# A change to a kernel

A Trainium2 kernel in raw Bass. Each change is traced through the code before it is run; then its result is given, and at the end why.

## The inputs

From the reference program:

~~~python
kernel_name = 'mk_adj_preln_d2_adj_r2_7d0e90'
~~~

The reference program's inputs, by name, type and shape:

~~~text
x: float32 [16, 512, 128]
adj: float32 [512, 512]
L0_gnn_alpha_train: float32 [512]
L0_gnn_w: float32 [128, 128]
L0_gnn_d: float32 [128]
L0_gnn_fc_in_w: float32 [128, 128]
L0_gnn_fc_in_b: float32 [128]
L1_gnn_Wc: float32 [128, 128]
L1_gnn_bc: float32 [128]
L1_gnn_g1: float32 [128]
L1_gnn_be1: float32 [128]
L1_gnn_Wq: float32 [128, 128]
L1_gnn_Wk: float32 [128, 128]
L1_gnn_Wv: float32 [128, 128]
L1_gnn_Wo: float32 [128, 128]
L1_gnn_bo: float32 [128]
L1_gnn_g2: float32 [128]
L1_gnn_be2: float32 [128]
L1_gnn_W1: float32 [128, 256]
L1_gnn_b1: float32 [256]
L1_gnn_W2: float32 [256, 128]
L1_gnn_b2: float32 [128]
L1_gnn_g3: float32 [128]
L1_gnn_be3: float32 [128]
~~~

## The kernel

This version passes the check below. Parts that the changes do not touch are left out, as marked.

~~~python
from contextlib import ExitStack
from math import comb
import concourse.bass as bass
from concourse import mybir
F32 = mybir.dt.float32
F32R = mybir.dt.float32r
BF16 = mybir.dt.bfloat16
ALU = mybir.AluOpType
ACT = mybir.ActivationFunctionType
AX = mybir.AxisListType
BATCH, N, D = 16, 512, 128
P = 128
NT = N // P
# ... lines 14 to 24 left out
ROWS = 9
# ... lines 26 to 41 left out
def unrolled(body, last, first=0):
# ... lines 43 to 46 left out
PAIRS = BATCH // 2
# ... lines 48 to 62 left out
def two_layers(nc, x, adj, alpha, w, d, fc_w, fc_b, Wc, bc, g1, be1, Wq, Wk, Wv, Wo, bo, g2, be2, W1, b1, W2, b2,
               g3, be3, out):
    x_dram = x.rearrange("b (t p) d -> p b t d", p=P)
    out_dram = out.rearrange("b (t p) d -> p b t d", p=P)
    with ExitStack() as whole:
        def tensor(ctx, name, shape, dt=F32):
            return ctx.enter_context(nc.sbuf_tensor(name, shape, dt))
        def sem(name):
            return whole.enter_context(nc.semaphore(name))
        psum = [whole.enter_context(nc.psum_tensor(f"bank{i}", [P, N], F32)) for i in range(8)]
        waited = (sem("dve_waited"), sem("pool_waited"))
        y = tensor(whole, "y", [P, BATCH * N])
        with ExitStack() as early:
            adjT = tensor(early, "adjT", [P, NT, N])
        L_lo = tensor(whole, "L_lo", [P, NT, N], F32R)
        mask = tensor(whole, "mask", [P, NT, N], BF16)
        ident = tensor(whole, "ident", [P, P])
        ones = tensor(whole, "ones", [P, P])
        exponent = tensor(whole, "exponent", [P, NT])
        two_over_lam = tensor(whole, "two_over_lam", [P, 1])
        one = Shared()
        one.row_in = tensor(whole, "row_in", [1, ROWS, D])
        one.bc_all = tensor(whole, "bc_all", [P, ROWS, D])
        one.Wcs = tensor(whole, "W_c", [P, D])
        one.Wqs = tensor(whole, "W_q", [P, D])
        one.Wks = tensor(whole, "W_k", [P, D])
        one.Wvs = tensor(whole, "W_v", [P, D])
        one.Wos = tensor(whole, "W_o", [P, D])
        one.W1s = tensor(whole, "W1s", [P, HID])
        one.W2s = tensor(whole, "W2s", [P, HT, D])
        one.b1s = tensor(whole, "b1s", [P, HT])
        one.stats = tensor(whole, "stats_a", [P, NT, 6])
        one.mv = tensor(whole, "mv_a", [P, NT, 2])
        one.var_eps = tensor(whole, "ve_a", [P, NT])
        one.rstd = [tensor(whole, f"rstd_a{i}", [P, NT]) for i in range(2)]
        one.minus_one = tensor(whole, "minus_one", [P, NT])
        one.mean_rstd = tensor(whole, "mean_rstd_a", [P, NT])
        one.shift = [tensor(whole, f"shift_a{i}", [P, NT]) for i in range(2)]
        one.h = [tensor(whole, f"h{i}", [P, NT, D]) for i in range(2)]
        one.y, one.Lnorm, one.ident, one.exponent = y, adjT, ident, exponent
        one.dve_waited, one.pool_waited = waited
        one.L_lo = L_lo
        one.b_stats, one.b_mv = tensor(whole, "stats_b", [P, NT, 6]), tensor(whole, "mv_b", [P, NT, 2])
        one.b_var_eps, one.b_rstd = tensor(whole, "ve_b", [P, NT]), tensor(whole, "rstd_b", [P, NT])
        one.v = [tensor(whole, "v_0", [P, NT, D]), None]
        with ExitStack() as early:
            one.S = tensor(early, "S", [P, NT, N])
            one.Sq = [tensor(early, f"Sq{i}", [P, NT, N], F32R) for i in range(2)]
            one.B = tensor(early, "B", [P, GROUP, GROUP, D])
            one.powers = tensor(early, "powers", [P, STEPS + 1, D + 1])
            one.U_rows = tensor(early, "U_rows", [GROUP, N])
            one.w_in, one.fc_in, one.wT, one.dwT = (tensor(early, n, [P, D]) for n in ("w_in", "fc_in", "wT", "dwT"))
        one.q_parts, one.k_parts = (tensor(whole, n, [P, 2, N], F32R) for n in ("q_parts", "k_parts"))
        one.q_stack, one.k_stack = [None, None], [None, None]
        one.q_stack[0], one.k_stack[0] = (tensor(whole, f"{n}_stack0", [P, HEADS, N], F32R) for n in "qk")
        one.x1 = [tensor(whole, "x1_0", [P, NT, D]), None]
        one.x1T = tensor(whole, "x1T", [P, N])
        one.convT = tensor(whole, "convT", [P, N])
        one.z, one.z_std, one.z_gain, one.z_norm = (
            tensor(whole, n, [P, NT, D]) for n in ("z", "z_std", "z_gain", "z_norm"))
        one.bounce = [[nc.dram_tensor(f"bounce_{n}{i}", (2, P, N), F32, kind="Internal").ap() for i in range(2)]
                      for n in "qk"]
        one.rows_loaded = sem("rows_loaded")
        one.weights_loaded = sem("weights_loaded")
        one.mlp_loaded = sem("mlp_loaded")
        one.rows_spread = sem("rows_spread")
        one.rows_copied = sem("rows_copied")
        one.stats_ready = sem("a_stats")
        one.mv_ready = sem("a_mv")
        one.pool_step = sem("a_pool")
        one.scales = sem("a_scales")
        one.h_ready = sem("h_ready")
        one.conv_psum, one.conv_ready, one.z_psum, one.z_ready = (
            sem(n) for n in ("conv_psum", "conv_ready", "z_psum", "z_ready"))
        one.b_stats_ready, one.b_mv_ready, one.b_pool = sem("b_stats"), sem("b_mv"), sem("b_pool")
        one.z_std_ready, one.z_gain_ready, one.z_norm_ready, one.x1_ready, one.x1_bo_ready = (
            sem(n) for n in ("z_std_ready", "z_gain_ready", "z_norm_ready", "x1_ready", "x1_bo_ready"))
        one.x1T_psum, one.x1T_ready = sem("x1T_psum"), sem("x1T_ready")
        one.q_psum, one.q_hi_ready, one.q_lo_ready = sem("q_psum"), sem("q_hi_ready"), sem("q_lo_ready")
        one.k_psum, one.k_hi_ready, one.k_lo_ready = sem("k_psum"), sem("k_hi_ready"), sem("k_lo_ready")
        one.v_psum, one.v_copied = sem("v_psum"), sem("v_copied")
        one.q_written, one.k_written = ([sem(f"{n}_written{i}") for i in range(2)] for n in "qk")
        one.stacked = [sem(f"stacked{i}") for i in range(2)]
# ... lines 146 to 166 left out
def normalise(act, one, b, s, t):
# ... lines 168 to 170 left out
    act.activation(one.h[s][:, t, :], one.y[:, bass.ds(b * N + t * D, D)], ACT.Relu,
# ... lines 172 to 174 left out
def flat(t):
    return t[:, :, :].rearrange("p t d -> p (t d)")
def products(left, right):
    (left_hi, left_lo), (right_hi, right_lo) = left, right
    return (left_hi, right_hi), (left_hi, right_lo), (left_lo, right_hi)
def conv(pe, one, bank, b, s, k):
    pe.wait_ge(one.h_ready, NT * b + k + 1)
    last = pe.matmul(bank[:, :], one.h[s][:, k, :], one.Lnorm[:, k, :], start=k == 0, stop=k == NT - 1)
    if k == NT - 1:
        last.then_inc(one.conv_psum, 1)
def conv_out(act, one, bank, b):
    act.wait_ge(one.conv_psum, b + 1)
    act.activation(one.convT[:, :], bank[:, :], ACT.Copy).then_inc(one.conv_ready, 1)
def conv_weights(pe, one, bank, b):
    pe.wait_ge(one.conv_ready, b + 1)
    for t in range(NT):
        last = pe.matmul(bank[:, t * D:(t + 1) * D], one.convT[:, t * P:(t + 1) * P], one.Wcs[:, :],
                         start=True, stop=True)
    last.then_inc(one.z_psum, 1)
def z_out(dve, one, bank, b):
    dve.wait_ge(one.z_psum, b + 1)
    at_least(dve, one.z_std_ready, b)
    dve.tensor_tensor(out=one.z[:, :, :], in0=bank[:, :].rearrange("p (t d) -> p t d", d=D),
                      in1=all_tiles(one, BC), op=ALU.add).then_inc(one.z_ready, 1)
def moments(dve, b, source, stats, stats_sem, mv, mv_sem, used_sem, used, dve_waited):
    at_least(dve, mv_sem, b)
    for t in range(NT):
        last = dve.bn_stats(stats[:, t, :], source(t))
# ... lines 203 to 207 left out
        last = dve.bn_aggr(mv[:, t, :], stats[:, t, :])
    last.then_inc(mv_sem, 1)
def y_moments(dve, one, b):
    moments(dve, b, lambda t: one.y[:, bass.ds(b * N + t * D, D)], one.stats, one.stats_ready, one.mv, one.mv_ready,
# ... lines 212 to 216 left out
def standardise(dve, out, source, mv, rstd, done):
    for t in range(NT):
        last = dve.tensor_scalar(out[:, t, :], source[:, t, :], mv[:, t, 0:1], rstd[:, t:t + 1],
                                 ALU.subtract, ALU.mult)
# ... lines 221 to 236 left out
def residual(dve, one, b, s):
    dve.wait_ge(one.z_norm_ready, b + 1)
    at_least(dve, one.x1T_psum, b - 1)
    at_least(dve, one.x1_bo_ready, b - 1)
    dve.scalar_tensor_tensor(out=flat(one.x1[s]), in0=flat(one.z_norm), scalar=0.0, in1=flat(one.h[s]),
                             op0=ALU.max, op1=ALU.add).then_inc(one.x1_ready, 1)
def x1_transpose(pe, one, bank, b, s):
    pe.wait_ge(one.x1_ready, b + 1)
    for t in range(NT):
        last = pe.transpose(bank[:, t * P:(t + 1) * P], one.x1[s][:, t, :], one.ident[:, :])
    last.then_inc(one.x1T_psum, 1)
def x1T_out(act, one, bank, b):
    act.wait_ge(one.x1T_psum, b + 1)
    at_least(act, one.v_psum, b)
    act.activation(one.x1T[:, :], bank[:, :], ACT.Copy).then_inc(one.x1T_ready, 1)
def k_product(pe, one, bank, b):
    pe.wait_ge(one.x1T_ready, b + 1)
    pe.matmul(bank[:, :], one.Wks[:, :], one.x1T[:, :], start=True, stop=True).then_inc(one.k_psum, 1)
def q_product(pe, one, bank, b):
    pe.matmul(bank[:, :], one.Wqs[:, :], one.x1T[:, :], start=True, stop=True).then_inc(one.q_psum, 1)
def v_product(pe, one, bank, b):
    for t in range(NT):
        last = pe.matmul(bank[:, t * D:(t + 1) * D], one.x1T[:, t * P:(t + 1) * P], one.Wvs[:, :],
                         start=True, stop=True)
    last.then_inc(one.v_psum, 1)
def k_hi_out(act, one, bank, b, s, half):
    act.wait_ge(one.k_psum, b + 1)
    if not (isinstance(b, int) and b == 0):
        act.wait_ge(one.k_written[1 - s], 16 * (half + s))
    act.activation(one.k_parts[:, 0, :], bank[:, :], ACT.Copy).then_inc(one.k_hi_ready, 1)
def q_hi_out(act, one, bank, b, s, half):
    act.wait_ge(one.q_psum, b + 1)
    if not (isinstance(b, int) and b == 0):
        act.wait_ge(one.q_written[1 - s], 16 * (half + s))
    act.activation(one.q_parts[:, 0, :], bank[:, :], ACT.Copy, scale=-float(HD) ** -0.5).then_inc(one.q_hi_ready, 1)
def k_lo_out(dve, one, bank, b):
    dve.wait_ge(one.k_hi_ready, b + 1)
    dve.tensor_tensor(out=one.k_parts[:, 1, :], in0=bank[:, :], in1=one.k_parts[:, 0, :].bitcast(F32),
                      op=ALU.subtract).then_inc(one.k_lo_ready, 1)
def q_lo_out(dve, one, bank, b):
    dve.wait_ge(one.q_hi_ready, b + 1)
    dve.scalar_tensor_tensor(out=one.q_parts[:, 1, :], in0=bank[:, :], scalar=-float(HD) ** -0.5,
                             in1=one.q_parts[:, 0, :].bitcast(F32), op0=ALU.mult,
                             op1=ALU.subtract).then_inc(one.q_lo_ready, 1)
def v_out(act, one, bank, b, s):
    act.wait_ge(one.v_psum, b + 1)
    act.activation(flat(one.v[s]), bank[:, :], ACT.Copy).then_inc(one.v_copied, 1)
def stack(sp, one, b, s, half):
    both = ((one.k_stack, one.k_lo_ready, one.k_parts, one.k_written, (0, 1, 0, 1)),
            (one.q_stack, one.q_lo_ready, one.q_parts, one.q_written, (0, 0, 1, 1)))
    for n, (_, ready, parts_of, written, _) in enumerate(both):
# ... lines 288 to 290 left out
    for n, (tile, _, _, written, part_of) in enumerate(both):
        sp.wait_ge(written[s], 16 * (half + 1))
# ... lines 293 to 296 left out
def layer0(nc, whole, tensor, sem, psum, x_dram, adj, alpha, w, d, fc_w, fc_b, rows, weights, mlp, one,
           y, adjT, mask, ident, ones, exponent, two_over_lam, waited):
    dve_waited, pool_waited = waited
    with ExitStack() as ctx:
        def sb(name, shape, dt=F32):
            return tensor(ctx, name, shape, dt)
# ... lines 303 to 315 left out
        B_parts = [sb(f"B_{part}", [P, GROUP, GROUP, D], F32R) for part in ("hi", "lo")]
# ... lines 317 to 321 left out
        S, Sq = one.S, one.Sq
# ... lines 323 to 346 left out
        x0_parts = [sb(f"x0_{part}", [P, NT, D], F32R) for part in ("hi", "lo")]
        halves = sb("halves", [P, 10, N], F32R)
        T_parts = [[halves[:, 2 * m + part, :] for part in range(2)] for m in range(GROUP)]
        Pn_parts = (halves[:, 0:NT, :], halves[:, NT:2 * NT, :])
        pair_parts = [halves[:, 6 + 2 * part:8 + 2 * part, :].rearrange("p t (k s d) -> p (t k) s d", k=2, s=2)
                      for part in range(2)]
        C1 = sb("C1", [P, NT, 2, D])
        C2 = sb("C2", [P, NT, D])
        A, Pn, PT = (y[:, i * NT * N:(i + 1) * NT * N].rearrange("p (t n) -> p t n", n=N) for i in range(3))
        PT_parts, P2T_parts, P3T_parts = (tuple(sb(f"{n}_{part}", [P, NT, N], F32R) for part in ("hi", "lo"))
# ... lines 357 to 399 left out
        T_hi_ready, T_lo_ready = ([sem(f"T{m}_{part}_ready") for m in range(GROUP)] for part in ("hi", "lo"))
# ... lines 401 to 421 left out
        with nc.Block() as block:
            @block.sync
            def _(sp):
# ... lines 425 to 427 left out
                def load_layer1_weights():
                    for n, row in enumerate(rows):
                        sp.dma_start(one.row_in[:, n, :], row.rearrange("(o d) -> o d", o=1)
                                     ).then_inc(one.rows_loaded, 16)
                    for tile, source in zip((one.Wcs, one.Wqs, one.Wks, one.Wvs, one.Wos), weights):
                        sp.dma_start(tile[:, :], source).then_inc(one.weights_loaded, 16)
# ... lines 434 to 438 left out
                def load_x(b, s, half):
# ... lines 440 to 449 left out
            def _(pool):
# ... lines 451 to 473 left out
                def x_and_bias(b, s):
                    pool.wait_ge(bias_ready, NT)
                    pool.wait_ge(x0_ready, b + 1)
                    pool.tensor_tensor(out=y[:, bass.ds(b * N, N)].rearrange("p (t d) -> p t d", d=D),
# ... lines 478 to 494 left out
                for mt in range(NT):
                    pool.wait_ge(Pn_hi_ready, mt + 1)
                    pool.tensor_tensor(out=Pn_parts[1][:, mt, :], in0=Pn[:, mt, :],
                                       in1=Pn_parts[0][:, mt, :].bitcast(F32), op=ALU.subtract
# ... lines 499 to 508 left out
            def _(pe):
# ... lines 510 to 526 left out
                def node_power(mt, parts, psum_sem):
                    for k in range(NT):
                        for n, (left, right) in enumerate(products(Pn_parts, parts)):
# ... lines 530 to 567 left out
                pe.wait_ge(one.rows_loaded, 16 * ROWS)
                row_flat = one.row_in[:, :, :].rearrange("o r d -> o (r d)")
                for c in range(3):
                    if c == 2:
                        pe.wait_ge(U_ready, GROUP)
                    cols = min(N, ROWS * D - c * N)
                    pe.matmul(psum[4 + c][:, 0:cols], ones[0:1, :], row_flat[:, c * N:c * N + cols], start=True,
# ... lines 575 to 612 left out
                def node_product(bank, power_parts):
                    for k in range(NT):
                        for n, (x, p) in enumerate(products(x0_parts, power_parts)):
                            last = pe.matmul(bank[:, :], x[:, k, :], p[:, k, :], start=k == 0 and n == 0,
                                             stop=k == NT - 1 and n == 2)
                    return last
                def pair_product(nt):
                    for k in range(NT):
                        for n, (power, c) in enumerate(products(P3T_parts, pair_parts)):
# ... lines 622 to 639 left out
                def feature_products(b, nt):
                    at_least(pe, C_ready, NT * b + nt - 1)
                    for m in range(GROUP):
                        if nt == 0:
                            pe.wait_ge(T_lo_ready[m], b + 1)
                        for n, (x, c) in enumerate(products(T_parts[m], B_parts)):
# ... lines 646 to 649 left out
                def early(p, place):
# ... lines 651 to 662 left out
                    if step == (0, "Y0_1"):
                        pe.wait_ge(one.weights_loaded, 16 * 5)
# ... lines 665 to 678 left out
                    if step == (1, "Y1_0"):
                        k_product(pe, one, SQ_BANK, 0)
                    if step == (1, "T2a"):
                        pe.wait_ge(one.k_lo_ready, 1)
                        q_product(pe, one, SQ_BANK, 0)
# ... lines 684 to 686 left out
                def pair(p):
# ... lines 688 to 691 left out
                    enters, leaves = within(p, 0, PAIRS - 1), within(p, 1, PAIRS)
                    first = p == 0
                    if enters:
# ... lines 695 to 708 left out
                    if enters:
# ... lines 710 to 720 left out
                    if enters:
# ... lines 722 to 738 left out
            def _(act):
# ... lines 740 to 746 left out
                for mt in range(NT):
                    act.wait_ge(adjT_psum, mt + 1)
                    act.activation(adjT[:, mt, :], psum[mt][:, :], ACT.Copy).then_inc(adjT_ready, 1)
                for mt in range(NT):
                    act.wait_ge(P_ready, NT + mt + 1)
                    act.activation(Pn_parts[0][:, mt, :], Pn[:, mt, :], ACT.Copy).then_inc(Pn_hi_ready, 1)
                for mt in range(NT):
                    act.wait_ge(PT_psum, mt + 1)
                    act.activation(PT_parts[0][:, mt, :], psum[mt][:, :], ACT.Copy).then_inc(PT_hi_ready, 1)
                def enter(b, s):
# ... lines 757 to 765 left out
                    act.activation(x0_parts[0][:, :, :], x0[:, :, :], ACT.Copy).then_inc(x0_hi_ready, 1)
                for mt in range(NT):
# ... lines 768 to 770 left out
                    act.activation(P2T_parts[0][:, mt, :], psum[mt][:, :], ACT.Copy).then_inc(PT_hi_ready, 1)
                act.wait_ge(B_step, STEPS + 1 + n_B)
                act.activation(B_parts[0][:, :, :, :], B[:, :, :, :], ACT.Copy).then_inc(B_hi_ready, 1)
                for mt in range(NT):
                    act.wait_ge(P3_psum, mt + 1)
                    act.activation(P3T_parts[0][:, mt, :], psum[mt][:, :], ACT.Copy).then_inc(PT_hi_ready, 1)
                def T_hi(m, b):
                    act.wait_ge(T_psum[m], b + 1)
                    act.activation(T_parts[m][0], psum[4 + m][:, :], ACT.Copy).then_inc(T_hi_ready[m], 1)
# ... lines 780 to 788 left out
                def C2_hi(b, s):
                    act.wait_ge(C_ready, NT * (b + 1))
                    at_least(act, Y0_psum, b - s)
                    act.activation(pair_parts[0][:, :, s, :], C2[:, :, :], ACT.Copy).then_inc(C2_hi_ready, 1)
                def Y1_hi(p, half):
                    if half == 0:
                        act.wait_ge(Y1_psum, 2 * p)
                    act.wait_ge(Y1_ready, 2 * p - 1 + half)
                    act.activation(pair_parts[0][:, 2 * half:2 * half + 2, :, :], C1[:, 2 * half:2 * half + 2, :, :],
                                   ACT.Copy).then_inc(Y1_hi_ready, 1)
                def pair(p):
                    a, b = 2 * p, 2 * p + 1
                    enters, leaves = within(p, 0, PAIRS - 1), within(p, 1, PAIRS)
# ... lines 802 to 804 left out
                    if enters:
# ... lines 806 to 821 left out
                    if enters:
                        T_hi(2, a)
                    square_out(p, "T2a")
                    if enters:
# ... lines 826 to 836 left out
                    if enters:
# ... lines 838 to 843 left out
                    if enters:
# ... lines 845 to 856 left out
            def _(dve):
# ... lines 858 to 863 left out
                def turned_lo(mt, parts, count):
                    dve.wait_ge(PT_hi_ready, count)
                    dve.tensor_tensor(out=parts[1][:, mt, :], in0=psum[mt][:, :],
                                      in1=parts[0][:, mt, :].bitcast(F32), op=ALU.subtract).then_inc(PT_lo_ready, 1)
# ... lines 868 to 921 left out
                def x_moments(b, s, half):
                    dve.wait_ge(x_loaded[s], 16 * (half + 1))
# ... lines 924 to 952 left out
                dve.tensor_scalar(shift[:, :], SQ_BANK[:, 0:1], 0.5 / N, TINY, ALU.mult,
# ... lines 954 to 964 left out
                for c in range(3):
                    cols = min(N, ROWS * D - c * N)
                    dve.wait_ge(one.rows_spread, c + 1)
                    dve.tensor_copy(one.bc_all[:, :, :].rearrange("p r d -> p (r d)")[:, c * N:c * N + cols],
# ... lines 969 to 977 left out
                def x0_lo(b):
                    dve.wait_ge(x0_hi_ready, b + 1)
                    dve.tensor_tensor(out=x0_parts[1][:, :, :], in0=x0[:, :, :],
                                      in1=x0_parts[0][:, :, :].bitcast(F32), op=ALU.subtract
                                      ).then_inc(x0_lo_ready, 1)
                def T_lo(m, b):
                    dve.wait_ge(T_hi_ready[m], b + 1)
                    dve.tensor_tensor(out=T_parts[m][1], in0=psum[4 + m][:, :],
                                      in1=T_parts[m][0].bitcast(F32), op=ALU.subtract
                                      ).then_inc(T_lo_ready[m], 1)
                def C_out(b, s, nt):
# ... lines 989 to 991 left out
                    x_tile = y[:, bass.ds(b * N + nt * D, D)]
# ... lines 993 to 997 left out
                def C2_lo(b, s):
                    dve.wait_ge(C2_hi_ready, b + 1)
                    dve.tensor_tensor(out=pair_parts[1][:, :, s, :], in0=C2[:, :, :],
                                      in1=pair_parts[0][:, :, s, :].bitcast(F32), op=ALU.subtract
                                      ).then_inc(C2_lo_ready, 1)
                def Y1_sum(p, half):
                    dve.wait_ge(Y1_psum, 2 * p - 1 + half)
                    own = C1[:, 2 * half:2 * half + 2, :, :].rearrange("p t s d -> p (t s d)")
                    dve.tensor_tensor(out=own, in0=psum[2 + half][:, :], in1=own, op=ALU.add).then_inc(Y1_ready, 1)
                def Y1_lo(p, half):
                    dve.wait_ge(Y1_hi_ready, 2 * p - 1 + half)
                    dve.tensor_tensor(out=pair_parts[1][:, 2 * half:2 * half + 2, :, :],
                                      in0=C1[:, 2 * half:2 * half + 2, :, :],
                                      in1=pair_parts[0][:, 2 * half:2 * half + 2, :, :].bitcast(F32),
                                      op=ALU.subtract).then_inc(Y1_lo_ready, 1)
                def y_out(p, half):
                    dve.wait_ge(Y0_psum, 2 * p - 1 + half)
                    own = y[:, bass.ds((2 * p - 2) * N, 2 * N)].rearrange("p (s t d) -> p s t d", s=2, t=NT)
                    own = own[:, :, 2 * half:2 * half + 2, :]
                    dve.tensor_tensor(out=own, in0=psum[2 + half][:, :].rearrange("p (t s d) -> p s t d", t=2, s=2),
                                      in1=own, op=ALU.add).then_inc(y_ready, 1)
                def early(p, at):
# ... lines 1020 to 1032 left out
                    if step == (0, "lam"):
# ... lines 1034 to 1049 left out
                        for t in range(NT):
                            own = adjT[:, t, t * P:(t + 1) * P]
                            dve.tensor_tensor(out=own, in0=own, in1=ident[:, :], op=ALU.subtract).then_inc(lam_step, 1)
# ... lines 1053 to 1070 left out
                def trace_out(p, place):
# ... lines 1072 to 1079 left out
                    if q in SHIFTED:
                        dve.scalar_tensor_tensor(out=mean_power[:, :], in0=trace[:, :], scalar=1.0 / N,
# ... lines 1082 to 1103 left out
                def trace_parts(p, place):
                    squaring = squaring_at(p, place)
                    if squaring and squaring[2] == NT - 1:
                        q, s, _ = squaring
# ... lines 1108 to 1117 left out
                def pair(p):
                    a, b = 2 * p, 2 * p + 1
                    enters, leaves = within(p, 0, PAIRS - 1), within(p, 1, PAIRS)
# ... lines 1121 to 1124 left out
                    if enters:
                        T_lo(0, a)
                    early(p, "z1_std")
                    if enters:
# ... lines 1129 to 1131 left out
                    if enters:
# ... lines 1133 to 1143 left out
                    if enters:
# ... lines 1145 to 1151 left out
                    if enters:
# ... lines 1153 to 1157 left out
                    if enters:
# ... lines 1159 to 1179 left out
                                early(p, "z1")
                def bias_rows_out():
                    dve.wait_ge(setup_psum, bias_turned)
                    dve.tensor_copy(U_rows[:, :], psum[1][0:GROUP, :]).then_inc(rows_ready, 1)
                    dve.tensor_copy(beta_rows[:, :], psum[2][0:GROUP, 0:GROUP * D]).then_inc(rows_ready, 1)
                def bias_out():
                    for nt in range(NT):
                        dve.wait_ge(bias_psum, nt + 1)
                        dve.tensor_copy(bias[:, nt, :, :].rearrange("p i d -> p (i d)"), psum[nt][:, 0:GROUP * D]
                                        ).then_inc(bias_ready, 1)
                x0_lo(0)
                for mt in range(NT):
                    turned_lo(mt, P3T_parts, 2 * NT + mt + 1)
                dve.wait_ge(B_hi_ready, 1)
                dve.tensor_tensor(out=B_parts[1][:, :, :, :], in0=B[:, :, :, :],
# ... lines 1195 to 1201 stand in the diff
AT_RINV, AT_SPREAD, AT_SPREAD_OUT, AT_O, AT_PROJ, AT_Z2 = 0, 3, 4, 8, 11, 12
AT_Z2_MOMENTS, AT_Z2_STD = 3, 5
TURN_LAG = 3
VALUES_LAG = 7
VALUES_STEP = 2
DVE_COPIES = (0, 7, 11, 13, 15)
AT_TRANSPOSE, AT_PRODUCTS = ((BATCH, 6), (BATCH, 9)), ((BATCH + 1, 2), (BATCH + 1, 5))
AT_W1_HI, AT_X2T_HI = (BATCH, 4), ((BATCH, 7), (BATCH, 10), (BATCH + 1, 3), (BATCH + 1, 6))
AT_HIDDEN = ((BATCH + 1, 2), (BATCH + 1, 5))
AT_W1_LO, AT_SPLIT_B2 = (BATCH, 5), (BATCH - 1, 11)
AT_X2T_LO = ((BATCH, 8), (BATCH, 11), (BATCH + 1, 3), (BATCH + 1, 8), (BATCH + 2, 3))
AT_Z3 = ((BATCH + 1, 10), (BATCH + 2, 4))
AT_L_HI, AT_L_LO = (1, 1), (1, 2)
RING = 4
TURNED = 8
# ... lines 1217 to 1220 left out
def layer1(nc, whole, tensor, sem, psum, one, out_dram, y, mask, ident, exponent, waited):
    dve_waited, pool_waited = waited
    x2 = tensor(whole, "x2", [P, BATCH * N])
    bc_all = one.bc_all
    Wos, W1s, W2s, b1s = one.Wos, one.W1s, one.W2s, one.b1s
    x2T = tuple((t[:, 0, :], t[:, 1, :]) for t in (one.q_parts, one.k_parts))
    W1_parts = tuple(one.q_stack[0][:, part, 0:HID] for part in range(2))
    gelu = ((flat(one.h[0]), flat(one.h[1])), (flat(one.z_gain), flat(one.z_norm)))
    W1_hi_ready, W1_lo_ready, x2T_psum, x2T_hi_ready, x2T_lo_ready, hid_psum, gelu_ready, mlp_psum, z3_ready = (
        sem(n) for n in ("W1_hi_ready", "W1_lo_ready", "x2T_psum", "x2T_hi_ready", "x2T_lo_ready", "hid_psum",
                         "gelu_ready", "mlp_psum", "z3_ready"))
    def x2_bank(b):
        return psum[4] if b < 2 else psum[b % 2]
    def transpose(pe, b):
# ... lines 1235 to 1243 left out
        bank = x2_bank(b)
        for t in range(NT):
            last = pe.transpose(bank[:, t * P:(t + 1) * P], x2[:, b * N + t * D:b * N + (t + 1) * D], ident[:, :])
# ... lines 1247 to 1249 left out
    def first_product(pe, b):
# ... lines 1251 to 1258 left out
        for j in range(HT):
            if b >= 2:
                pe.wait_ge(gelu_ready, HT * (b - 2) + j + 1)
            for n, (w, x) in enumerate(products(W1_parts, x2T[b % 2])):
# ... lines 1263 to 1291 left out
    def transposed_hi(act, b):
        act.wait_ge(x2T_psum, b + 1)
        if b < 2:
            act.wait_ge((one.q_written[1], one.k_written[1])[b], 16 * (BATCH // 2))
        act.activation(x2T[b % 2][0], x2_bank(b)[:, :], ACT.Copy).then_inc(x2T_hi_ready, 1)
    def transposed_lo(dve, b):
        dve.wait_ge(x2T_hi_ready, b + 1)
        dve.tensor_tensor(out=x2T[b % 2][1], in0=x2_bank(b)[:, :], in1=x2T[b % 2][0].bitcast(F32),
                          op=ALU.subtract).then_inc(x2T_lo_ready, 1)
# ... lines 1301 to 1314 left out
    def z3_moments(dve, b):
        dve.wait_ge(mlp_psum, b + 1)
        at_least(dve, z3_std_ready, b - 1)
        dve.tensor_tensor(out=z3[b % 2][:, :], in0=psum[6 + b % 2][:, :], in1=x2[:, b * N:(b + 1) * N],
# ... lines 1319 to 1340 left out
    def scales_3(pool, b):
# ... lines 1342 to 1344 left out
        pool.tensor_tensor(out=y_be3[b % 2][:, :, :], in0=y[:, b * N:(b + 1) * N].rearrange("p (t d) -> p t d", d=D),
# ... lines 1346 to 1354 left out
    def split_b2(dve):
        row = one.bc_all[0:2, B2:B2 + 1, :].broadcast_to([2, NT, D])
        dve.wait_ge(one.z_psum, BATCH)
        dve.tensor_scalar(ones_parts, ident[0:2, :], 0.0, 1.0, ALU.mult, ALU.add).then_inc(b2_step, 1)
        dve.tensor_copy(b2_hi[:, :, :], row).then_inc(b2_step, 1)
        dve.wait_ge(b2_step, 2)
        dve.tensor_tensor(out=b2_rest[0], in0=row, in1=b2_hi[:, :, :].bitcast(F32),
                          op=ALU.subtract).then_inc(b2_step, 1)
        dve.wait_ge(b2_step, 3)
        dve.tensor_scalar(b2_rest[1], b2_rest[0], ident[0:2, 1:2], None, ALU.mult).then_inc(b2_step, 1)
        dve.wait_ge(b2_step, 4)
        dve.scalar_tensor_tensor(out=b2_parts[:, :, :], in0=b2_hi[:, :, :].bitcast(F32), scalar=ident[0:2, 0:1],
                                 in1=b2_rest[1], op0=ALU.mult, op1=ALU.add).then_inc(b2_step, 1)
    with ExitStack() as ctx:
        def sb(name, shape, dt=F32):
            return tensor(ctx, name, shape, dt)
# ... lines 1371 to 1376 stand in the diff
        one.q_stack[1], one.k_stack[1] = (sb(f"{n}_stack1", [P, HEADS, N], F32R) for n in "qk")
        q_stack, k_stack, v = one.q_stack, one.k_stack, one.v
        prob = [sb(f"prob{i}", [P, N]) for i in range(RING)]
        low = sb("low", [P, TURNED])
        probT = [sb(f"probT{i}", [P, NT, P]) for i in range(TURNED)]
# ... lines 1382 to 1393 stand in the diff
            sem(n) for n in ("z2_std_ready", "z2_gain_ready", "sums_inv_ready"))
        x1_ready, x1_bo_ready, x1T_ready, q_lo_ready, k_lo_ready, v_copied, stacked = (
            one.x1_ready, one.x1_bo_ready, one.x1T_ready, one.q_lo_ready, one.k_lo_ready, one.v_copied, one.stacked)
        scores_psum, masked, exp_done, turned_psum = (
            sem(n) for n in ("scores_psum", "masked", "exp_done", "turned_psum"))
        copied_act, copied_dve = sem("copied_act"), sem("copied_dve")
        o_psum, rinv_ready, spread_psum, spread_ready, oT_ready = (
            sem(n) for n in ("o_psum", "rinv_ready", "spread_psum", "spread_ready", "oT_ready"))
        proj_psum, z2_ready, c_stats, c_mv, c_pool, x2_ready = (
            sem(n) for n in ("proj_psum", "z2_ready", "c_stats", "c_mv", "c_pool", "x2_ready"))
        z3, z3_std = prob[0:2], prob[2:4]
        y_be3, result, z3_gain = probT[0:2], probT[2:4], probT[4]
        stats3, mv3 = sb("stats3", [P, NT, 6]), [sb(f"mv3{i}", [P, NT, 2]) for i in range(2)]
        ve3, mean_rstd3 = one.var_eps, one.mean_rstd
        rstd3, shift3 = ([sb(f"{n}{i}", [P, NT]) for i in range(2)] for n in ("rstd3", "shift3"))
        ones_parts, b2_parts, b2_hi = L_parts[0][0:2, 0, 0:P], h_parts[0][0:2, :, :], h_parts[1][0:2, :, :]
# ... lines 1410 to 1414 left out
        A_BANK, B_BANK = psum[4], psum[5]
        STACK_DMAS = 2 * STACKS * 16
        def parts(r):
# ... lines 1418 to 1420 left out
        def proj_bank(e):
            return B_BANK if e < BATCH - 1 else psum[7]
# ... lines 1423 to 1425 left out
        with nc.Block() as block:
            @block.sync
            def _(sp):
                unrolled(lambda b, s, half: stack(sp, one, b, s, half), BATCH, first=1)
# ... lines 1430 to 1436 left out
            def _(pool):
                def split_h(b, s):
# ... lines 1439 to 1443 left out
                    pool.tensor_tensor(out=h_parts[1][:, :, :], in0=one.h[s][:, :, :],
                                       in1=h_parts[0][:, :, :].bitcast(F32), op=ALU.subtract
# ... lines 1446 to 1452 left out
                def add_bo(b, s):
                    pool.wait_ge(x1_ready, b + 1)
                    at_least(pool, z2_ready, b - 1)
                    pool.tensor_tensor(out=x1_bo[s][:, :, :], in0=x1[s][:, :, :], in1=all_tiles(one, BO),
                                       op=ALU.add).then_inc(x1_bo_ready, 1)
                def round_(r, s, half):
                    enters, attends, leaves = parts(r)
# ... lines 1460 to 1463 left out
                    e = r - 3
                    if within(r, 3, BATCH + 2):
                        inverse_root(pool, e, mv_c, c_mv, ve_c, rstd_c, c_pool, z2_std_ready, e, exponent, pool_waited)
                        pool.wait_ge(z2_std_ready, e + 1)
                        pool.tensor_tensor(out=z2_gain[:, :, :], in0=z2_std[:, :, :], in1=all_tiles(one, G2),
                                           op=ALU.mult).then_inc(z2_gain_ready, 1)
                        pool.wait_ge(z2_gain_ready, e + 1)
                        pool.tensor_tensor(out=x2[:, bass.ds(e * N, N)].rearrange("p (t d) -> p t d", d=D),
                                           in0=z2_gain[:, :, :], in1=all_tiles(one, BE2), op=ALU.add
                                           ).then_inc(x2_ready, 1)
                    if within(r, 0, BATCH - 3):
                        h_scales(pool, one, r + 2, s)
                    if enters:
                        add_bo(r, s)
                    if within(r, 0, BATCH - 2):
# ... lines 1479 to 1484 stand in the diff
                round_(BATCH + 2, 0, BATCH // 2 + 1)
                for b in range(1, BATCH):
                    scales_3(pool, b)
            @block.tensor
            def _(pe):
                def scores(a, s, u, half):
                    if u == 0:
                        pe.wait_ge(stacked[s], STACK_DMAS * half)
                    at_least(pe, masked, UNITS * a + u - 1)
# ... lines 1494 to 1499 stand in the diff
                        pass
                    elif u < 2:
                        copy_wait(pe, batch - 1, u - 2 + UNITS)
                    else:
                        copy_wait(pe, batch, u - 2)
                    for mt in range(NT):
                        last = pe.transpose(psum[2 + u % 2][:, mt * P:(mt + 1) * P],
                                            prob[u % RING][:, mt * P:(mt + 1) * P], ident[:, :])
                    last.then_inc(turned_psum, 1)
                def values(batch, s, t, first):
                    if first == 0:
                        tile_units = range(HEADS * t, HEADS * (t + 1))
                        for by_dve in (False, True):
                            mine = [u for u in tile_units if (u in DVE_COPIES) == by_dve]
                            if mine:
# ... lines 1515 to 1527 left out
                def round_(r, s, half):
                    enters, attends, leaves = parts(r)
                    a, e = r - 1, r - 2
                    for u in range(UNITS):
                        if u >= TURN_LAG and attends:
                            turn(a, u - TURN_LAG)
                        if u < TURN_LAG and leaves:
                            turn(e, u - TURN_LAG + UNITS)
                        if u + 1 < UNITS and attends:
                            scores(a, 1 - s, u + 1, half + s)
                        if u + 1 == UNITS and enters:
                            scores(r, s, 0, half + 1)
                        if u == AT_X1T and enters:
                            x1_transpose(pe, one, A_BANK, r, s)
                        if u == AT_SPREAD and leaves:
                            pe.wait_ge(rinv_ready, e + 1)
                            pe.wait_ge(v_copied, min(r, BATCH))
                            bank = spread_bank(r)
                            for t in range(NT):
                                last = pe.transpose(bank[:, t * P:(t + 1) * P], rinv[:, t * P:(t + 1) * P],
                                                    ident[:, :])
# ... lines 1549 to 1557 stand in the diff
                                pe.wait_ge(h_lo_ready, r)
                                pe.wait_ge(L_lo_ready, 1)
                            k = u - AT_CONV
                            for n, (h_part, L_part) in enumerate(products(h_parts, L_parts)):
                                last = pe.matmul(A_BANK[:, :], h_part[:, k, :], L_part[:, k, :],
                                                 start=k == 0 and n == 0, stop=k == NT - 1 and n == 2)
                            if k == NT - 1:
                                last.then_inc(one.conv_psum, 1)
                        if u == AT_PROJ and leaves:
                            pe.wait_ge(oT_ready, e + 1)
                            for t in range(NT):
                                last = pe.matmul(proj_bank(e)[:, t * D:(t + 1) * D], oT[:, t * P:(t + 1) * P],
                                                 Wos[:, :], start=True, stop=True)
                            last.then_inc(proj_psum, 1)
                        if u == AT_Z and within(r, 0, BATCH - 2):
                            conv_weights(pe, one, A_BANK, r + 1)
                        if u == AT_V and enters:
# ... lines 1575 to 1590 left out
            def _(act):
                def copy_turned(batch, u):
                    act.wait_ge(turned_psum, UNITS * batch + u + 1)
                    act.activation(probT[u % TURNED][:, :, :].rearrange("p t n -> p (t n)"), psum[2 + u % 2][:, :],
                                   ACT.Copy).then_inc(copied_act, 1)
                def round_(r, s, half):
                    enters, attends, leaves = parts(r)
                    a, e = r - 1, r - 2
                    for u in range(UNITS):
                        if attends:
                            if u == 0:
                                at_least(act, sums_inv_ready, a - 1)
                            act.wait_ge(masked, UNITS * a + u + 1)
                            act.activation(prob[u % RING][:, :], prob[u % RING][:, :], ACT.Exp,
                                           bias=low[:, u % TURNED:u % TURNED + 1], scale=-1.0,
                                           accum_out=row_sums[1 - s][:, u:u + 1]).then_inc(exp_done, 1)
                        if (r, u) == AT_L_HI:
                            act.activation(L_parts[0][:, :, :], one.Lnorm[:, :, :], ACT.Copy).then_inc(L_hi_ready, 1)
                        x = (u - TURN_LAG) % UNITS
                        if x not in DVE_COPIES:
                            if u < TURN_LAG and leaves:
                                copy_turned(e, x)
# ... lines 1613 to 1618 stand in the diff
                        if u == AT_Q_HI and enters:
                            q_hi_out(act, one, A_BANK, r, s, half)
                        if u in AT_H and within(r, 0, BATCH - 3):
                            normalise(act, one, r + 2, s, AT_H.index(u))
                        if u == 0 and within(r, 2, BATCH - 2):
                            normalise(act, one, r + 1, 1 - s, NT - 1)
                        if u == AT_V_OUT and enters:
                            v_out(act, one, B_BANK, r, s)
                        if u == AT_SPREAD_OUT and leaves:
                            act.wait_ge(spread_psum, e + 1)
                            at_least(act, oT_ready, e)
                            act.activation(spread[:, :], spread_bank(r)[:, :], ACT.Copy).then_inc(spread_ready, 1)
                        if u == AT_CONV_OUT and within(r, 0, BATCH - 2):
                            conv_out(act, one, A_BANK, r + 1)
                        if (r, u) == AT_W1_HI:
                            act.wait_ge(one.mlp_loaded, 16 * 3)
                            act.wait_ge(scores_psum, UNITS * (BATCH - 1))
                            act.activation(W1_parts[0], W1s[:, :], ACT.Copy).then_inc(W1_hi_ready, 1)
# ... lines 1637 to 1648 left out
            def _(dve):
# ... lines 1650 to 1653 left out
                def round_(r, s, half):
                    enters, attends, leaves = parts(r)
                    a, e = r - 1, r - 2
                    finishes = within(r, 3, BATCH + 2)
                    for u in range(UNITS):
# ... lines 1659 to 1665 left out
                        if (r, u) == AT_L_LO:
                            dve.wait_ge(L_hi_ready, 1)
                            dve.tensor_tensor(out=L_parts[1][:, :, :], in0=one.Lnorm[:, :, :],
                                              in1=L_parts[0][:, :, :].bitcast(F32), op=ALU.subtract).then_inc(L_lo_ready, 1)
                        x = (u - TURN_LAG) % UNITS
                        if x in DVE_COPIES:
                            if u < TURN_LAG and leaves:
                                copy_turned(e, x)
                            if u >= TURN_LAG and attends:
                                copy_turned(a, x)
                        if u == AT_X1 and enters:
                            residual(dve, one, r, s)
                        if u == AT_Y_MOMENTS and within(r, 0, BATCH - 3):
                            y_moments(dve, one, r + 2)
                        if u == AT_RINV and leaves:
# ... lines 1681 to 1686 stand in the diff
                            q_lo_out(dve, one, A_BANK, r)
                        if u == AT_O and leaves:
                            dve.wait_ge(o_psum, NT * (e + 1))
                            dve.wait_ge(spread_ready, e + 1)
                            at_least(dve, proj_psum, e)
                            dve.tensor_tensor(out=oT[:, :], in0=psum[6 + s][:, :], in1=spread[:, :],
                                              op=ALU.mult).then_inc(oT_ready, 1)
                        if u == AT_Z_OUT and within(r, 0, BATCH - 2):
                            z_out(dve, one, A_BANK, r + 1)
                        if u == AT_Z2 and leaves:
# ... lines 1697 to 1703 stand in the diff
                        if u == AT_Z2_MOMENTS and finishes:
                            f = r - 3
                            dve.wait_ge(z2_ready, f + 1)
                            moments(dve, f, lambda t: z2[:, t, :], stats_c, c_stats, mv_c, c_mv, z2_std_ready, f,
                                    dve_waited)
                        if u == AT_Z_STD and within(r, 0, BATCH - 2):
                            z_standard(dve, one, r + 1)
                        if u == AT_Z2_STD and finishes:
                            dve.wait_ge(c_pool, 2 * f + 2)
                            at_least(dve, z2_gain_ready, f)
                            standardise(dve, z2_std, z2, mv_c, rstd_c, z2_std_ready)
                        if (r, u) == AT_W1_LO:
                            dve.wait_ge(W1_hi_ready, 1)
                            dve.tensor_tensor(out=W1_parts[1], in0=W1s[:, :], in1=W1_parts[0].bitcast(F32),
                                              op=ALU.subtract).then_inc(W1_lo_ready, 1)
# ... lines 1719 to 1736 left out
def kernel(**inputs):
# ... lines 1738 to 1747 left out
    args.append(nc.dram_tensor("out_dram", (BATCH, N, D), _mybir.dt.float32, kind="ExternalOutput").ap())
    two_layers(nc, *args)
    return _run(nc, [arrays], core_ids=[0]).results[0]["out_dram"]
~~~

## The check

Each version is built for the chip and then run in the instruction-level simulator with its race detector on. The run must end, and the outputs must be finite and agree with the reference within bounds. A version can fail by a data race, a semaphore race, a deadlock, NaN or inf, wrong values, a read of memory that it has not written, or a refusal by the build. The simulator fills memory that was never written with NaN and refuses most reads of bytes that still belong to an earlier tile.

## Change 1, to the kernel above

~~~diff
--- before.py
+++ after.py
@@ -1195,7 +1195,7 @@
                                   in1=B_parts[0][:, :, :, :].bitcast(F32), op=ALU.subtract).then_inc(B_lo_ready, 1)
                 for p in range(PAIRS + 1):
                     pair(p)
-AT_X1, AT_X1T, AT_X1T_OUT, AT_K, AT_Q, AT_K_HI, AT_Q_HI, AT_K_LO, AT_Q_LO = 1, 2, 2, 3, 4, 3, 4, 4, 5
+AT_X1, AT_X1T, AT_X1T_OUT, AT_X1T_LO, AT_K, AT_Q, AT_K_HI, AT_Q_HI, AT_K_LO, AT_Q_LO = 1, 2, 2, 2, 3, 4, 3, 4, 4, 5
 AT_V, AT_V_OUT = 14, 14
 AT_CONV, AT_CONV_OUT, AT_Z, AT_Z_OUT, AT_Z_MOMENTS, AT_Z_STD = 6, 9, 10, 11, 12, 14
 AT_Y_MOMENTS, AT_H = 9, (11, 12, 13)
@@ -1371,6 +1371,8 @@
         stats_c, mv_c = sb("stats_c", [P, NT, 6]), sb("mv_c", [P, NT, 2])
         ve_c, rstd_c = sb("ve_c", [P, NT]), sb("rstd_c", [P, NT])
         z2_std = sb("z2_std", [P, NT, D])
+        x1T_parts = tuple(sb(f"x1T_{part}", [P, N], F32R) for part in ("hi", "lo"))
+        Wk_parts, Wq_parts = (tuple(sb(f"{n}_{part}", [P, D], F32R) for part in ("hi", "lo")) for n in ("W_k", "W_q"))
         one.x1[1], one.v[1] = sb("x1_1", [P, NT, D]), sb("v_1", [P, NT, D])
         x1 = one.x1
         x1_bo = [sb(f"x1_bo{i}", [P, NT, D]) for i in range(2)]
@@ -1382,12 +1384,11 @@
         row_sums = [sb(f"row_sums{i}", [P, UNITS]) for i in range(2)]
         sums_inv = sb("sums_inv", [P, UNITS])
         rinv = sb("rinv", [P, UNITS * HD])
-        spread = sb("spread", [P, N])
-        oT = sb("oT", [P, N])
-        z2 = sb("z2", [P, NT, D])
-        z2_gain = sb("z2_gain", [P, NT, D])
+        spread, oT = one.Lnorm[:, 0, :], one.Lnorm[:, 1, :]
+        z2, z2_gain = (one.Lnorm[:, i, :].rearrange("p (t d) -> p t d", d=D) for i in (2, 3))
         L_parts = (sb("L_hi", [P, NT, N], F32R), one.L_lo)
         h_parts = tuple(sb(f"h_{part}", [P, NT, D], F32R) for part in ("hi", "lo"))
+        x1T_hi_ready, x1T_lo_ready, W_split = sem("x1T_hi_ready"), sem("x1T_lo_ready"), sem("W_split")
         L_hi_ready, L_lo_ready, h_hi_ready, h_lo_ready = (
             sem(n) for n in ("L_hi_ready", "L_lo_ready", "h_hi_ready", "h_lo_ready"))
         z2_std_ready, z2_gain_ready, sums_inv_ready = (
@@ -1479,6 +1480,12 @@
                         z_root(pool, one, r + 1)
                     if within(r, 0, BATCH - 2):
                         norm_z(pool, one, r + 1)
+                pool.wait_ge(one.weights_loaded, 16 * 5)
+                for n, (source, (hi, lo)) in enumerate(((one.Wks, Wk_parts), (one.Wqs, Wq_parts))):
+                    pool.tensor_copy(hi[:, :], source[:, :]).then_inc(W_split, 1)
+                    pool.wait_ge(W_split, 2 * n + 1)
+                    pool.tensor_tensor(out=lo[:, :], in0=source[:, :], in1=hi[:, :].bitcast(F32),
+                                       op=ALU.subtract).then_inc(W_split, 1)
                 add_bo(0, 0)
                 unrolled(round_, BATCH + 2, first=1)
                 scales_3(pool, 0)
@@ -1494,6 +1501,10 @@
                     t, head = divmod(u, HEADS)
                     pe.matmul(psum[u % 2][:, :], q_stack[s][:, head, t * P:(t + 1) * P], k_stack[s][:, head, :],
                               start=True, stop=True).then_inc(scores_psum, 1)
+                def split_product(pe, bank, parts):
+                    for n, (w, x) in enumerate(products(parts, x1T_parts)):
+                        last = pe.matmul(bank[:, :], w[:, :], x[:, :], start=n == 0, stop=n == 2)
+                    return last
                 def turn(batch, u):
                     pe.wait_ge(exp_done, UNITS * batch + u + 1)
                     if isinstance(batch, int) and batch == 0 and u < 2:
@@ -1549,9 +1560,12 @@
                             last.then_inc(spread_psum, 1)
                         if u == AT_K and enters:
                             at_least(pe, oT_ready, r - 2)
-                            k_product(pe, one, psum[7 - s], r)
+                            pe.wait_ge(W_split, 4)
+                            pe.wait_ge(x1T_lo_ready, r)
+                            split_product(pe, psum[7 - s], Wk_parts).then_inc(one.k_psum, 1)
                         if u == AT_Q and enters:
-                            q_product(pe, one, A_BANK, r)
+                            pe.wait_ge(x1T_ready, r + 1)
+                            split_product(pe, A_BANK, Wq_parts).then_inc(one.q_psum, 1)
                         if AT_CONV <= u < AT_CONV + NT and within(r, 0, BATCH - 2):
                             if u == AT_CONV:
                                 pe.wait_ge(q_lo_ready, r + 1)
@@ -1613,6 +1627,11 @@
                             if u >= TURN_LAG and attends:
                                 copy_turned(a, x)
                         if u == AT_X1T_OUT and enters:
+                            act.wait_ge(one.x1T_psum, r + 1)
+                            act.wait_ge(one.q_psum, r)
+                            act.activation(x1T_parts[0][:, :], A_BANK[:, :], ACT.Copy).then_inc(x1T_hi_ready, 1)
+                        if u == AT_K_HI and enters:
+                            act.wait_ge(x1T_lo_ready, r)
                             x1T_out(act, one, A_BANK, r)
                         if u == AT_K_HI and enters:
                             k_hi_out(act, one, psum[7 - s], r, s, half)
@@ -1681,6 +1700,11 @@
                             dve.wait_ge(exp_done, UNITS * (e + 1))
                             at_least(dve, rinv_ready, e)
                             dve.reciprocal(sums_inv[:, :], row_sums[s][:, :]).then_inc(sums_inv_ready, 1)
+                        if u == AT_X1T_LO and enters:
+                            dve.wait_ge(x1T_hi_ready, r)
+                            dve.tensor_tensor(out=x1T_parts[1][:, :], in0=A_BANK[:, :],
+                                              in1=x1T_parts[0][:, :].bitcast(F32), op=ALU.subtract
+                                              ).then_inc(x1T_lo_ready, 1)
                         if u == AT_K_LO and enters:
                             k_lo_out(dve, one, psum[7 - s], r)
                         if u == AT_Q_LO and enters:
@@ -1697,7 +1721,7 @@
                             dve.wait_ge(proj_psum, e + 1)
                             dve.wait_ge(x1_bo_ready, e + 1)
                             at_least(dve, z2_std_ready, e)
-                            dve.tensor_tensor(out=flat(z2), in0=proj_bank(e)[:, :], in1=flat(x1_bo[s]),
+                            dve.tensor_tensor(out=one.Lnorm[:, 2, :], in0=proj_bank(e)[:, :], in1=flat(x1_bo[s]),
                                               op=ALU.add).then_inc(z2_ready, 1)
                         if u == AT_Z_MOMENTS and within(r, 0, BATCH - 2):
                             z_moments(dve, one, r + 1)
~~~

### Trace

1. The hunks, in order.
- Constants: `AT_X1T_LO` = 2 is added.
- SBUF: `x1T_parts` (2 × [P,512] F32R), `Wk_parts` and `Wq_parts` (4 × [P,128] F32R) are added.
- `spread`, `oT`, `z2`, `z2_gain` stop being tensors and become `one.Lnorm[:, 0..3, :]`. Three semaphores are new: `x1T_hi_ready`, `x1T_lo_ready`, `W_split`.
- Pool: splits W_k and W_q before `add_bo(0, 0)`.
- PE: `split_product`; k goes into `psum[7 - s]` and q into `A_BANK`, with new waits.
- ACT: a copy of `A_BANK` to x1T hi at u=2; `x1T_out` moves to u=3.
- DVE: x1T lo at u=2; the z2 sum is written to `Lnorm[:, 2, :]`.

2. Space. Added: 2 × 2048 + 4 × 512 = 6144 bytes per partition. Removed: 4 × 2048 = 8192. The total falls, so space is no new problem.

3. Weight split. Pool waits `weights_loaded` ≥ 80, all five DMAs. For n=0, the copy raises `W_split` to 1, the wait is for 1, and the subtract raises it to 2. For n=1, the copy is gated only by program order: its increment could be taken for the subtract's, yet both sit on Pool and the next wait is for 3. With copy 0 known complete, 3 needs both the n=0 subtract and the n=1 copy. PE waits 4, which is all increments. Both operands are SBUF, legal for Pool.

4. x1T hi, r=1. PE transposes into `A_BANK` and raises `x1T_psum` to 2. ACT waits 2 and `q_psum` ≥ 1, which layer 0's `q_product(..., 0)` gave. ACT writes hi, `x1T_hi_ready`=1. DVE waits 1, writes lo, `x1T_lo_ready`=1. At u=3 ACT waits 1 and runs `x1T_out`, `x1T_ready`=2; PE meanwhile waits lo ≥ 1 and runs the three k products into `psum[6 or 7]`. ACT then reaches `k_hi_out`, waiting for `k_psum` 2, which needs only `x1T_lo_ready` and `W_split`. No cycle.

5. Could q overwrite `A_BANK` while ACT still copies it? PE waits `x1T_ready` ≥ r+1 at u=4, which follows that ACT copy, and the DVE read precedes it through `x1T_lo_ready`. Could hi be overwritten at r=2 under PE's q of r=1? ACT waits `q_psum` ≥ 2, raised by the last of the three q products; the k products are earlier on PE, whose matmuls complete in program order according to the Trainium skill's TensorE page. The lo write follows hi. At r=15 the numbers are 16, 15, 15: the same pattern. The group flags `start=n == 0, stop=n == 2` open and close one group per bank.

6. Who owns the bytes of `one.Lnorm`? `one.Lnorm` is `adjT`. The allocation reads: `with ExitStack() as early: adjT = tensor(early, "adjT", [P, NT, N])`, followed outside it by `L_lo = tensor(whole, "L_lo", [P, NT, N], F32R)`. The inner stack closes at once, so adjT's 8192 bytes are released, and the next tensor, of the same 8192 bytes, is L_lo. The same idiom releases `S` and `Sq` for `q_parts` and its neighbours. L_lo therefore lies on adjT. The DVE subtraction at `AT_L_LO` = (1, 2), from `one.Lnorm` to `L_parts[1]`, is an in-place update: after it the bytes hold the low half of L.

7. Is Lnorm dead once that subtraction has run? Under its old name, yes. Under the name `L_lo`, no: PE reads `L_parts[1]` through `products(h_parts, L_parts)`, term (h_hi, L_lo), at u = 6..9 of every round with `within(r, 0, BATCH - 2)`, meaning r = 1 to 14 at least up to the helper's bound.

8. First overwrites. Round 1: `leaves` does not hold with e = -1, so L_lo is intact for that round's conv. Round 2, e = 0: ACT at u=4 waits `spread_psum` ≥ 1, then writes `spread` into plane 0. `spread_psum` comes from PE after round 1's conv, so round 1's reads are ordered before it.

9. Is round 2's conv read of plane 0 at u=6 ordered against that ACT write? PE waits `q_lo_ready` ≥ 3, `h_lo_ready` ≥ 2 and `L_lo_ready` ≥ 1. q_lo follows `q_hi_out`, which ACT issues at u=4 before the spread block. h for batch 3 is finished by ACT at u=0 of round 2. PE's `turn(1, 3)` needs the exp of unit 3 and the copy of unit 1 at latest, both ahead of the spread write on ACT. `scores` at u=6 waits `masked` ≥ 22, a DVE step; the printed DVE code waits for `spread_ready` only at u=8. No printed wait places the write before the read, and none places it after. The omitted masking lines are unseen, but a mask has no reason to depend on spread.

10. The other planes. DVE writes oT into plane 1 at u=8 after `o_psum` and `spread_ready`; PE reads plane 1 at u=7 and raises `conv_psum` for that convolution only at k=3, which neither of these waits asks for, so again the read and write lack a printed edge. z2 enters plane 2 at u=12 of round 2 after `proj_psum`, which follows that conv; round 3's conv then reads z2 values as L_lo. z2_gain does the same to plane 3 in round 3.

11. Even with an order, the values fail: attention outputs and reciprocals of size far above a rounding remainder would multiply h_hi in the convolution from round 2 on, giving finite but badly wrong z.

12. Weighing. The k/q split closes. The move into `Lnorm` destroys `L_lo`, which is live to the end of the convolutions. Wrong numbers would be certain in a completed run, but the unordered ACT write against the PE read in round 2 comes earlier, and the race detector checks the accesses as they happen. A refusal for another tensor's bytes is possible at the same read. The forecast is a data race on the shared adjT/L_lo bytes.

Verdict before the run: it fails with a data race (chance of passing: 4 in 100).

### Result

The version failed with a data race.

~~~text
RaceCondition: Single-core race (core 0)
READ(L_lo) without proper synchronization with prior op WRITE(adjT) which is Activation instruction #298, but this READ is only synchronized with Activation instructions through #297.
Prior Instruction I-10402 : ACT Activation wait:S[spread_psum]>=1 out=[dt.float32@adjT_set:[[2048, 128], [1, 512]]] in=[dt.float32@bank5_set:[[512, 128], [1, 512]], 0, 1, 0] func=ActivationFunctionType.Copy  update:S[spread_ready]++1
Current Instruction I-6154 :  PE Matmult out=[dt.float32@bank4_set:[[512, 128], [1, 512]]] in=[dt.float32r@L_lo_set:[[2048, 128], [1, 512]], dt.float32r@h_hi_set:[[512, 128], [1, 128]]] start_tensor_calc=False stop_tensor_calc=False tile_size=(128, 128) tile_position=(0, 0) 
~~~

## Trying a fix

Step 9 found it: ACT #298 (I-10402, after `spread_psum` ≥ 1) writes `spread` over `adjT`, and PE's I-6154 reads those bytes as `L_lo`, synchronized only through #297. All four temporaries must leave `one.Lnorm`; the space saved must come from storage that is really dead.

~~~diff
--- before.py
+++ after.py
@@ -82,5 +82,6 @@
         two_over_lam = tensor(whole, "two_over_lam", [P, 1])
         one = Shared()
-        one.row_in = tensor(whole, "row_in", [1, ROWS, D])
+        one.row_space = tensor(whole, "row_in", [P, ROWS, D])
+        one.row_in = one.row_space[0:1, :, :]
         one.bc_all = tensor(whole, "bc_all", [P, ROWS, D])
         one.Wcs = tensor(whole, "W_c", [P, D])
@@ -1385,6 +1386,7 @@
         sums_inv = sb("sums_inv", [P, UNITS])
         rinv = sb("rinv", [P, UNITS * HD])
-        spread, oT = one.Lnorm[:, 0, :], one.Lnorm[:, 1, :]
-        z2, z2_gain = (one.Lnorm[:, i, :].rearrange("p (t d) -> p t d", d=D) for i in (2, 3))
+        spread, oT = flat(one.row_space[:, 0:NT, :]), sb("oT", [P, N])
+        z2 = one.row_space[:, NT:2 * NT, :]
+        z2_gain = x2[:, (BATCH - 1) * N:BATCH * N].rearrange("p (t d) -> p t d", d=D)
         L_parts = (sb("L_hi", [P, NT, N], F32R), one.L_lo)
         h_parts = tuple(sb(f"h_{part}", [P, NT, D], F32R) for part in ("hi", "lo"))
@@ -1722,5 +1724,5 @@
                             dve.wait_ge(x1_bo_ready, e + 1)
                             at_least(dve, z2_std_ready, e)
-                            dve.tensor_tensor(out=one.Lnorm[:, 2, :], in0=proj_bank(e)[:, :], in1=flat(x1_bo[s]),
+                            dve.tensor_tensor(out=flat(z2), in0=proj_bank(e)[:, :], in1=flat(x1_bo[s]),
                                               op=ALU.add).then_inc(z2_ready, 1)
                         if u == AT_Z_MOMENTS and within(r, 0, BATCH - 2):
~~~

`L_lo` stays intact. The row staging, already 4608 bytes per partition, holds `spread` and `z2` after layer 0; `z2_gain` borrows batch 15 of `x2`, whose final sum is elementwise in place. Only `oT` is new, so 6144 added bytes meet 6144 saved: the total of the passing kernel. Remaining risks are an unprinted use of the row staging, the sliced view, and a fault of the k/q split that the race hid. The printed waits make a pass likely. Chance of passing: 83 in 100.

The patched version passed the check.

The run confirms that the k/q split passes with `L_lo` left alone and that the memory fits; the patched version was not run on a chip. The patch cures the fault and adds no wait, keeping the whole split. It gives up independent storage: `z2_gain` relies on batch 15 of `x2` being written last. The three reuses were tested only together. Left-out lines may use the row staging or batch 15 of `x2`, and only the pass speaks for those.

## Why change 1 failed

A name does not own bytes: scratch may go only where every tensor on those bytes is dead, and a read needs an ordering with each write to them. The message shows both rules. Before the change the four temporaries had tensors of their own, which protected `L_lo` after `AT_L_LO`. A semaphore alone would not help: round 3's convolution would still read a spread. A chip would compute wrong values too (not run).

The trace in hindsight. The forecast was right. Steps 6 to 9 decided it, and they hold. Step 6's inference about the allocator is settled by READ(L_lo) against WRITE(adjT). Step 9's remark that "a mask has no reason to depend on spread" was a guess on left-out lines; the message bears it out. Step 10's missing edge for oT rests on left-out `o_psum` lines and stays open. The wrong values of step 11 were never reached in the failing run, and in the patched version none of the four temporaries lies on `L_lo`.

To carry over. When scratch is moved onto a tensor that looks dead, check whether its allocation scope closed early and which later tensor now owns the bytes, then find the last read under every name the bytes have, and make sure that the first scratch write is ordered after it.
